# A change to a kernel

A Trainium2 kernel in raw Bass. Each change is traced through the code before it is run; then its result is given, and at the end why.

## The inputs

The reference program's inputs, by name, type and shape:

~~~text
x: float32 [6250, 128]
src: int32 [100000]
dst: int32 [100000]
L0_gnn_W: float32 [128, 128]
L0_gnn_att_src: float32 [8, 16]
L0_gnn_att_dst: float32 [8, 16]
L0_gnn_bias: float32 [128]
L0_gnn_bn_gamma: float32 [128]
L0_gnn_bn_beta: float32 [128]
L1_gnn_W: float32 [128, 128]
L1_gnn_b: float32 [128]
L1_gnn_gamma: float32 [128]
L1_gnn_beta: float32 [128]
L2_gnn_W_pre: float32 [256, 128]
L2_gnn_b_pre: float32 [128]
L2_gnn_W_post: float32 [1664, 128]
L2_gnn_b_post: float32 [128]
L2_gnn_W_lin: float32 [128, 128]
L2_gnn_b_lin: float32 [128]
L2_gnn_gamma: float32 [128]
L2_gnn_beta: float32 [128]
L3_gnn_W_l: float32 [128, 128]
L3_gnn_b_l: float32 [128]
L3_gnn_W_r: float32 [128, 128]
L3_gnn_b_r: float32 [128]
L3_gnn_att: float32 [128]
L3_gnn_bias: float32 [128]
~~~

## The kernel

This version passes the check below. Parts that the changes do not touch are left out, as marked.

~~~python
import concourse.bass as bass
from concourse import mybir
from contextlib import ExitStack
import math
F32, I32, BF16 = mybir.dt.float32, mybir.dt.int32, mybir.dt.bfloat16
ALU, ACT, AX = mybir.AluOpType, mybir.ActivationFunctionType, mybir.AxisListType
P = 128
D = 128
N = 6250
E = 100000
TILES = -(-N // P)
LAST = N - (TILES - 1) * P
CHUNKS = -(-E // P)
FULL = E // P
TAIL = E - FULL * P
GROUP = 8
GROUPS = -(-(CHUNKS + TILES - 1) // GROUP)
# ... lines 18 to 29 left out
PICKS = -(-CHUNKS // GROUP)
PICKED = PICKS * GROUP
RING = 16
# ... lines 33 to 37 left out
def whole_program_tensors(nc, ctx):
# ... lines 39 to 41 left out
    g["gathered"] = [ctx.enter_context(nc.semaphore(f"gathered{b}")) for b in range(4)]
    g["rows_gathered"] = [16 * IT, 0, 0, 0]
    g["picked"] = [ctx.enter_context(nc.semaphore(f"picked{r}")) for r in range(4)]
# ... lines 45 to 47 left out
    sb("ones", [P, P], F32)
    sb("mhalf", [P, P], F32)
    sb("loc", [P, SPAD], F32)
    sb("src_idx", [P, SPAD], I32)
    sb("chunk_src", [P, PICKED], I32)
    sb("rows", [65, SPAD], I32)
    g["tile_row"], g["slot_row"] = g["rows"][0:1, :], g["rows"][32:33, :]
    g["batch_row"] = g["rows"][64:65, 0:GROUPS]
    sb("rs_out", [P, TILES], F32)
    sb("cnt", [P, TILES], F32)
    sb("X", [P, TILES, D], F32)
    sb("end_idx", [P, TILES], I32)
    sb("norms", [P, 6], F32)
    sb("W0", [D, D + 2 * HEADS], F32)
    sb("b0", [D, 1], F32)
    sb("W1", [D, D], F32)
    sb("b1", [D, 1], F32)
    sb("W2", [D, 2 * D], F32)
    sb("b_pre", [P, D], F32)
    sb("WF", [P, PNA_PARTS, D], F32)
    sb("b_fused", [D, 1], F32)
    sb("W3", [D, 2 * D + 1], F32)
    sb("b3", [P, 2 * D + 1], F32)
    sb("att", [D, 1], F32)
    sb("bias3", [P, D], F32)
    for name, shape, dt in (
        ("step_rows", (CHUNKS + 2, 2 * P), I32),
        ("keys", (P + SPAD * P + P,), F32),
        ("row_loc", (SPAD * P,), BF16),
        ("row_start", (SPAD * P,), BF16),
        ("row_end", (SPAD * P,), BF16),
        ("row_first", (SPAD * P,), BF16),
        ("tab0", (TILES * P, D + HEADS), F32),
        ("tab1", (TILES * P, D), F32),
        ("tab2", (TILES * P, D), F32),
        ("tab3", (TILES * P, D + 1), F32),
        ("own2", (TILES * P, D), F32),
        ("ht2", (P, TILES * P), F32),
        ("ends2", ((STEPS + 1) * P, 2 * D), F32),
    ):
        g[name] = nc.dram_tensor("dr_" + name, shape, dt, kind="Internal").ap()
    return g
def wait(eng, sem, value):
    if isinstance(value, int) and value <= 0:
        return
    eng.wait_ge(sem, value)
def wait_alone(eng, sem, value, stood):
    if isinstance(value, int) and value <= 0:
        return
    eng.wait_ge(sem, value)
    if not isinstance(value, int):
        eng.sem_inc(stood, 1)
def in_groups_of_two(eng, body):
    body(0, 0, 0)
    body(1, 0, 1)
    with eng.Fori(1, GROUPS // 2) as i:
        body(2 * i, i, 0)
        body(2 * i + 1, i, 1)
def in_groups_of_four(eng, body):
    rounds = GROUPS // 4
    for b in range(4):
        body(b, 0, b)
    with eng.Fori(1, rounds - 1) as i:
        for b in range(4):
            body(4 * i + b, i, b)
    for b in range(4):
        body(4 * (rounds - 1) + b, rounds - 1, b)
def is_first(k):
    return isinstance(k, int) and k == 0
def is_last(k):
    return isinstance(k, int) and k == GROUPS - 1
def load_tiles(nc, engine, row, lo, n, top=TILES - 1):
    _, vals = nc.values_load_multi_w_load_instructions(
        row[0:1, bass.ds(lo, n)], engines=[engine], min_val=0, max_val=top,
        skip_runtime_bounds_check_because="the row is clamped to the last tile when it is built")
    return vals
def load_slots(nc, engine, g, lo):
    _, vals = nc.values_load_multi_w_load_instructions(
        g["slot_row"][:, bass.ds(lo, GROUP)], engines=[engine], min_val=0, max_val=RING * GROUP - 1,
        skip_runtime_bounds_check_because="the row holds the low bits of the chunks' numbers")
# ... lines 128 to 134 stand in the diff
        self.nc, self.g, self.prefix, self.all = nc, g, prefix, []
        self.held = ExitStack()
    def __call__(self, name):
        self.all.append(self.held.enter_context(self.nc.semaphore(self.prefix + name)))
        return self.all[-1]
    def retire(self):
        if self.g["retired"] is not None:
            self.g["retired"].held.close()
        self.g["retired"] = self
def clear_retired(g, sp):
    if g["retired"] is not None:
        for s in g["retired"].all:
            sp.sem_clear(s)
def build_steps(nc, g, x, src, dst, w, H0, XPA, lo_f, hi_f):
    with ExitStack() as ctx:
        def sb(name, shape, dt):
            return ctx.enter_context(nc.sbuf_tensor(name, shape, dt))
        sem = Semaphores(nc, g, "")
        CN = 3
        NCN = -(-TILES // CN)
        XCN = 4
        NC0 = D + 2 * HEADS
        RT = 2 * CN
        NRT = -(-TILES // RT)
        last_dst = sb("last_dst", [P, IT], I32)
        tail = sb("tail", [3, 2 * P], I32)
        fin = sb("fin", [P, IT], F32)
        big = sb("big", [P, IT], F32)
        itmp = sb("itmp", [P, IT], I32)
        iota_p = sb("iota_p", [P, IT], F32)
        iota_s = sb("iota_s", [P, SPAD], F32)
        ints = sb("ints", [P, SPAD], I32)
        intp = sb("intp", [P, IT], I32)
        before = sb("before", [P, IT, SPAD], BF16)
        ones_bf = sb("ones_bf", [P, P], BF16)
        tile_f = sb("tile_f", [1, SPAD], F32)
        chunk_f = sb("chunk_f", [P, IT], F32)
        chunk_i = sb("chunk_i", [P, IT], I32)
        tile_c = sb("tile_c", [P, IT], F32)
        edges = sb("edges", [P, IT, 2 * P], I32)
        ef = sb("ef", [P, IT, 2 * P], F32)
        locp = sb("locp", [P, IT, P], F32)
        v = sb("v", [P, IT, P], F32)
        v2 = sb("v2", [P, IT, P], F32)
        key = sb("key", [P, IT, P], F32)
        kprev = sb("kprev", [P, IT, P], F32)
        knext = sb("knext", [P, IT, P], F32)
        padrow = sb("padrow", [1, P], F32)
        b_loc = sb("b_loc", [P, IT, P], BF16)
        b_start = sb("b_start", [P, IT, P], BF16)
        b_end = sb("b_end", [P, IT, P], BF16)
        b_first = sb("b_first", [P, IT, P], BF16)
        carried = sb("carried", [P, IT], F32)
        carried_own = sb("carried_own", [P, IT], F32)
        by_chunk = sb("by_chunk", [P, IT, P], I32)
        by_chunk_f = sb("by_chunk_f", [P, IT, P], F32)
        slots = sb("slots", [33, SPAD], I32)
        ready = sb("ready", [65, GROUPS], I32)
        raw = sb("raw", [SRC_ROWS, SRC_COLS], I32)
        part = ints[0:SRC_ROWS, 0:SRC_COLS]
        row_stats = sb("row_stats", [P, TILES, 6], F32)
        row_mv = sb("row_mv", [P, TILES, 2], F32)
        rstd = sb("rstd", [P, TILES], F32)
        nmr = sb("nmr", [P, TILES], F32)
        HT = sb("HT", [P, 2, CN * P], F32)
        ps_c = ctx.enter_context(nc.psum_tensor("ps_c", [P, 2, 512], F32))
        ps_p = ctx.enter_context(nc.psum_tensor("ps_p", [P, 512], F32))
        ps_t = ctx.enter_context(nc.psum_tensor("ps_t", [P, 3, 512], F32))
        ps_o = ctx.enter_context(nc.psum_tensor("ps_o", [P, 512], F32))
        ps_n = ctx.enter_context(nc.psum_tensor("ps_n", [P, IT], F32))
        HALF = SPAD // 2
        WT = sb("WT", [P, P], F32)
        att01 = sb("att01", [P, 2], F32)
        first_of = sb("first_of", [P, HEADS], F32)
        own_head = sb("own_head", [P, HEADS], F32)
        AB = sb("AB", [P, 2 * HEADS], F32)
        first_loads = [
            (g["W0"][:, 0:D], w["L0_gnn_W"]),
            (att01[:, 0:1], w["L0_gnn_att_src"].rearrange("h (f o) -> (h f) o", o=1)),
            (att01[:, 1:2], w["L0_gnn_att_dst"].rearrange("h (f o) -> (h f) o", o=1)),
# ... lines 215 to 248 left out
        readied = sem("readied")
# ... lines 250 to 278 left out
        with nc.Block() as block:
            @block.gpsimd
            def _(pool):
# ... lines 282 to 306 left out
                for k in range(IT):
                    pool.indirect_dma_start(
                        out=edges[:, k, :], out_offset=None, in_=g["step_rows"][:, :],
                        in_offset=bass.IndirectOffsetOnAxis(ap=chunk_i[:, k:k + 1], axis=0)).then_inc(gathered, 16)
# ... lines 311 to 401 left out
            def _(dve):
                V = nc.vector
                n = [0]
                def step(ins):
                    n[0] += 1
                    ins.then_inc(v_done, 1)
                def then(ins):
                    step(ins)
                    dve.wait_ge(v_done, n[0])
                dve.wait_ge(setup, 12)
                def tell_apart():
                    dve.wait_ge(raw_in, 16)
                    V.tensor_single_scalar(part, raw[:], P - 1, op=ALU.bitwise_and).then_inc(split, 1)
                    dve.wait_ge(split, 1)
                    V.tensor_copy(lo_f[:], part).then_inc(split, 1)
                    dve.wait_ge(split, 2)
                    V.tensor_single_scalar(part, raw[:], 7, op=ALU.logical_shift_right).then_inc(split, 1)
                    dve.wait_ge(split, 3)
                    V.tensor_copy(hi_f[:], part).then_inc(split, 1)
                def row_statistics(i):
                    dve.wait_ge(x_in[root_tiles(i).start // (XCN * CN)], 16)
                    for t in range(root_tiles(i).start, root_tiles(i).stop):
                        ins = V.bn_stats(row_stats[:, t, :], g["X"][:, t, :])
                    ins.then_inc(n_stats, 1)
                    dve.wait_ge(n_stats, i + 1)
                    for t in range(root_tiles(i).start, root_tiles(i).stop):
                        ins = V.bn_aggr(row_mv[:, t, :], row_stats[:, t, :])
                    ins.then_inc(n_var, 1)
                def row_shift(i):
                    dve.wait_ge(n_root, i + 1)
                    V.scalar_tensor_tensor(nmr[:, root_tiles(i)], row_mv[:, root_tiles(i), 0], -1.0, rstd[:, root_tiles(i)],
                                           ALU.mult, ALU.mult).then_inc(n_shift, 1)
                V.tensor_copy(g["iota_row"][:], ints[:, 0:P]).then_inc(consts, 1)
                V.tensor_copy(iota_s[:], ints[:]).then_inc(consts, 1)
                V.tensor_copy(iota_p[:], intp[:]).then_inc(consts, 1)
                V.tensor_copy(g["iota_col"][:], intp[:, 0:1]).then_inc(consts, 1)
                dve.wait_ge(consts, 5)
                dve.wait_ge(first_in, 16 * len(first_loads))
                V.tensor_scalar(first_of[:], g["iota_row"][:, 0:HEADS], -float(HF), g["iota_col"][:], ALU.mult, ALU.add).then_inc(ab_done, 1)
                dve.wait_ge(ab_done, 1)
                V.tensor_scalar(own_head[:], first_of[:], 0.0, None, ALU.is_ge).then_inc(ab_done, 1)
                dve.wait_ge(ab_done, 2)
                V.scalar_tensor_tensor(own_head[:], first_of[:], float(HF), own_head[:], ALU.is_lt, ALU.mult).then_inc(ab_done, 1)
                dve.wait_ge(ab_done, 3)
                V.tensor_scalar(AB[:, 0:HEADS], own_head[:], att01[:, 0:1], None, ALU.mult)
                V.tensor_scalar(AB[:, HEADS:2 * HEADS], own_head[:], att01[:, 1:2], None, ALU.mult).then_inc(ab_done, 1)
                tell_apart()
                row_statistics(0)
                row_statistics(1)
                row_shift(0)
                dve.wait_ge(last_in, 48)
                then(V.tensor_single_scalar(itmp[:], last_dst[:], 7, op=ALU.logical_shift_right))
                then(V.tensor_tensor(fin[:], itmp[:], iota_p[:], ALU.add))
                then(V.tensor_scalar(big[:], iota_p[:], float(CHUNKS), 1e6, ALU.is_ge, ALU.mult))
                then(V.tensor_tensor(fin[:], fin[:], big[:], ALU.max))
                for k in range(IT):
                    ins = V.tensor_scalar(before[:, k, :], iota_s[:], fin[:, k:k + 1], None, ALU.is_gt)
                step(ins)
                row_shift(1)
                row_statistics(2)
                row_statistics(3)
                row_shift(2)
                dve.wait_ge(counted, 1)
                then(V.tensor_copy(chunk_f[:], ps_n[:]))
                then(V.tensor_copy(chunk_i[:], chunk_f[:]))
                row_shift(3)
                then(V.tensor_tensor(tile_c[:], iota_p[:], chunk_f[:], ALU.subtract))
                then(V.tensor_scalar(tile_c[:], tile_c[:], float(TILES - 1), float(P), ALU.min, ALU.mult))
                for h in range(2):
                    cols = slice(h * HALF, (h + 1) * HALF)
                    ins = V.tensor_tensor(tile_f[:, cols], iota_s[0:1, cols], ps_c[0:1, h, 0:HALF], ALU.subtract)
                then(ins)
                for h in range(2):
                    ins = V.tensor_copy(slots[32:33, h * HALF:(h + 1) * HALF], ps_c[32:33, h, 0:HALF])
                then(ins)
                V.tensor_scalar(g["tile_row"][:], tile_f[:], float(TILES - 1), None, ALU.min).then_inc(consts, 1)
                last_chunks = ps_c[64:65, :, 0:HALF].rearrange("o h (k s) -> o h k s", s=GROUP)[:, :, :, GROUP - 1]
                for h, width in enumerate((HALF // GROUP, GROUPS - HALF // GROUP)):
                    lo = h * (HALF // GROUP)
                    ins = V.tensor_scalar(ready[64:65, lo:lo + width], last_chunks[:, h, 0:width], float(GROUP), None, ALU.add)
                ins.then_inc(readied, 1)
# ... lines 483 to 489 stand in the diff
                then(V.tensor_copy(ef[:], edges[:]))
                row_shift(4)
                row_statistics(5)
                V_tile = tile_c[:].unsqueeze(2).to_broadcast([P, IT, P])
                V.tensor_tensor(locp[:], ef[:, :, P:2 * P], V_tile, ALU.subtract).then_inc(turned, 1)
                dve.wait_ge(turned, 1)
                V.tensor_scalar(v[:], locp[:], 0.0, None, ALU.is_ge).then_inc(turned, 1)
                dve.wait_ge(turned, 2)
                V.scalar_tensor_tensor(v2[:], locp[:], float(P), v[:], ALU.is_lt, ALU.mult).then_inc(turned, 1)
                row_shift(5)
                dve.wait_ge(turned, 3)
                then(V.scalar_tensor_tensor(locp[:], locp[:], 1.0, v2[:], ALU.add, ALU.mult))
                step(V.scalar_tensor_tensor(key[:], ef[:, :, P:2 * P], 1.0, v2[:], ALU.add, ALU.mult))
                row_statistics(6)
                step(V.tensor_scalar(b_loc[:], locp[:], -1.0, None, ALU.add))
                row_statistics(7)
                row_shift(6)
                row_statistics(8)
                row_shift(7)
                row_shift(8)
                def cols(k):
                    return slice(k * P, (k + 1) * P)
                for k in range(IT):
                    dve.wait_ge(edges_turned, k + 1)
                    wide = slice(k * P, min((k + 1) * P, PICKED))
                    V.tensor_copy(g["src_idx"][:, cols(k)], ps_c[:, k % 2, P:2 * P])
                    V.tensor_scalar(g["loc"][:, cols(k)], ps_c[:, k % 2, 0:P], -1.0, None, ALU.add)
                    V.tensor_copy(g["chunk_src"][:, wide], ps_c[:, k % 2, 2 * P:2 * P + wide.stop - wide.start]).then_inc(edges_taken, 1)
                dve.wait_ge(near_in, 32)
                V.tensor_tensor(carried[:], key[:, :, 0], kprev[:, :, 0], ALU.is_equal).then_inc(first_step, 1)
                dve.wait_ge(first_step, 1)
                V.scalar_tensor_tensor(carried_own[:], key[:, :, 0], 0.0, carried[:], ALU.is_gt, ALU.mult).then_inc(first_step, 1)
                V.tensor_tensor(v[:], key[:], key[:, :, 0:1].to_broadcast([P, IT, P]), ALU.is_equal).then_inc(first_step, 1)
                dve.wait_ge(first_step, 3)
                V.tensor_tensor(v[:], v[:], carried_own[:].unsqueeze(2).to_broadcast([P, IT, P]), ALU.mult).then_inc(first_step, 1)
                dve.wait_ge(first_step, 4)
                V.tensor_scalar(b_first[:], v[:], -1.0, BIG, ALU.add, ALU.mult).then_inc(first_step, 1)
                dve.wait_ge(first_step, 5)
                then(V.tensor_tensor(v[:], key[:], kprev[:], ALU.not_equal))
                step(V.tensor_scalar(b_start[:], v[:], -BIG, None, ALU.mult))
                then(V.tensor_tensor(v2[:], key[:], knext[:], ALU.not_equal))
                step(V.tensor_scalar(b_end[:], v2[:], -BIG, None, ALU.mult))
                then(V.tensor_tensor(key[:], locp[:], v2[:], ALU.mult))
                for k in range(IT):
                    dve.wait_ge(ends_turned, k + 1)
                    V.tensor_scalar(g["loc_end"][:, cols(k)], ps_c[:, k % 2, 3 * P:4 * P], -1.0, None, ALU.add).then_inc(ends_taken, 1)
                dve.wait_ge(ends_taken, IT)
                dve.wait_ge(edges_taken, IT)
                dve.wait_ge(split, 4)
            @block.tensor
            def _(pe):
                def count_chunks():
                    pe.wait_ge(v_done, 5)
                    for h in range(2):
                        for k in range(IT):
                            nc.tensor.matmul(ps_c[:, h, 0:HALF], ones_bf[:], before[:, k, h * HALF:(h + 1) * HALF],
                                             start=(k == 0), stop=(k == IT - 1))
                    for s in range(IT):
                        for k in range(IT):
                            ins = nc.tensor.matmul(ps_n[:, s:s + 1], before[:, k, s * P:(s + 1) * P], ones_bf[:, 0:1],
                                                   start=(k == 0), stop=(k == IT - 1))
                    ins.then_inc(counted, 1)
                def turn_rows(j):
                    pe.wait_ge(n_rows, j + 1)
                    wait(pe, n_ht, j - 1)
                    for u in range(own_width(j)):
                        ins = nc.tensor.transpose(ps_t[:, j % 2, u * P:(u + 1) * P], H0[:, j * CN + u, :], g["eye"][:])
                    ins.then_inc(n_turned, 1)
                def project(j):
                    pe.wait_ge(n_ht, j + 1)
                    wait(pe, n_xpa, j - 1)
                    for u in range(own_width(j)):
                        ins = nc.tensor.matmul((ps_p, ps_o)[j % 2][:, u * NC0:(u + 1) * NC0], HT[:, j % 2, u * P:(u + 1) * P],
                                               g["W0"][:], start=True, stop=True)
                    ins.then_inc(n_product, 1)
                pe.wait_ge(first_in, 16 * len(first_loads))
                pe.wait_ge(consts, 5)
                nc.tensor.transpose(ps_t[:, 0, 0:P], g["W0"][:, 0:D], g["eye"][:]).then_inc(w_turned, 1)
                count_chunks()
                pe.wait_ge(ab_done, 4)
# ... lines 570 to 580 left out
                for j in range(NCN + 1):
# ... lines 582 to 585 left out
                    if 10 <= j < 14:
                        if j == 10:
                            pe.wait_ge(v_done, 13)
                            pe.wait_ge(readied, 4)
# ... lines 590 to 599 left out
class ResidualNorm:
    def __init__(self, nc, g, ctx, name, norm, ch, products, rows_ring, residual=True):
# ... lines 602 to 604 left out
        def sb(n, shape, dt=F32):
            return ctx.enter_context(nc.sbuf_tensor(name + n, shape, dt))
# ... lines 607 to 661 left out
        V = self.nc.vector
# ... lines 663 to 696 left out
        V = self.nc.vector
# ... lines 698 to 749 left out
def gather_step(g, pool, table, out, step, gathered):
    pool.indirect_dma_start(out=out, out_offset=None, in_=table,
                            in_offset=bass.IndirectOffsetOnAxis(ap=g["src_idx"][:, step:step + 1], axis=0)).then_inc(gathered, 16)
def onehot_rows(nodes, loc, k):
    return (nodes[:].unsqueeze(1).to_broadcast([P, GROUP, P]),
            loc[:, bass.ds(k * GROUP, GROUP)].unsqueeze(2).to_broadcast([P, GROUP, P]))
def gat_pass(nc, g, table, XPA, ACC, lo_f, hi_f):
# ... lines 757 to 761 left out
    with ExitStack() as ctx:
        def sb(n, shape, dt=F32):
            return ctx.enter_context(nc.sbuf_tensor("e_" + n, shape, dt))
        def ps(n, shape):
            return ctx.enter_context(nc.psum_tensor("e_" + n, shape, F32))
# ... lines 767 to 808 left out
        before, beyond = ET[0:ROWS, 192:193], ET[0:ROWS, 200:201]
# ... lines 810 to 862 left out
        with nc.Block() as block:
# ... lines 864 to 891 left out
            def _(sp):
                clear_retired(g, sp)
                def body(k, i, b):
                    c = b % 2
                    wait(sp, st_done, k - 1)
                    sp.dma_start(LR[:, c, :], g["row_loc"][bass.ds(k * SLOTS, SLOTS)].partition_broadcast(P)).then_inc(locrow_in[c], 16)
# ... lines 898 to 902 left out
                    for t, row in ((MS, "row_start"), (ME, "row_end"), (MF, "row_first")):
                        steps = g[row][bass.ds(k * SLOTS, SLOTS)].rearrange("(s e) -> s e", e=P)
# ... lines 905 to 907 left out
            def _(act):
# ... lines 909 to 916 left out
                def squares(k, b, steps):
                    if steps[0] == 0:
                        nc.scalar.copy(LOC[:, b, :], g["loc"][:, bass.ds(k * GROUP, GROUP)]).then_inc(loc_in, 1)
# ... lines 920 to 932 left out
                def whole_steps(k, b):
                    wait_alone(act, beyond_done, k - 1, stood)
                    nc.scalar.copy(passed[:, b % 2].rearrange("o d (h s) -> o d h s", h=heads),
                                   whole[:, bass.ds(k, 1)].rearrange("o k d s -> o (k d) s").unsqueeze(2).to_broadcast([1, 2, heads, GROUP])
# ... lines 937 to 959 left out
            def _(dve):
# ... lines 961 to 987 left out
                def edge_scores(k, i, b):
                    dve.wait_ge(gathered[b], base[b] + 16 * GROUP * (i + 1))
                    dve.wait_ge(dp_done, k + 1)
                    V.tensor_reduce(out=Z[:], in_=dp.rearrange("p s c h -> p s h c"), op=ALU.add, axis=AX.X).then_inc(summed, 1)
# ... lines 992 to 1004 left out
                def over_steps(k, b):
# ... lines 1006 to 1013 left out
                    V.scalar_tensor_tensor(row_f[:, :, 0], from_f[:, :, GROUP - 1], last_of[:, bass.ds(k, 1)], ends_last,
# ... lines 1015 to 1025 left out
                def differences(k, b):
# ... lines 1027 to 1029 left out
                    V.tensor_tensor(RH[:, p, :, WC:AC], stab.rearrange("p h s -> p s h"),
                                    has[:, bass.ds(k * GROUP, GROUP)].unsqueeze(2).to_broadcast([P, GROUP, heads]), ALU.mult)
# ... lines 1032 to 1040 left out
                def factors_of_nodes(k):
                    dve.wait_ge(factors_done, k + 1)
                    V.tensor_scalar(R[:], factors, others[:, bass.ds(k, 1)], None, ALU.max).then_inc(r_done, 1)
                def tiles_of(k):
                    return load_tiles(nc, mybir.EngineType.DVE, g["tile_row"], k * GROUP, GROUP)
                def rescale(k, tiles):
                    dve.wait_ge(r_done, k + 1)
                    dve.wait_ge(acc_done, CHANGES * k + 1)
                    for cols in (slice(0, D), slice(D, WC)):
                        rows = ACC[:, bass.ds(tiles[0], 1), cols].rearrange("p o (h f) -> p (o h) f", h=heads)
                        V.tensor_tensor(rows, rows, R[:].unsqueeze(2).to_broadcast([P, heads, rows.shape[2]]),
                                        ALU.mult).then_inc(acc_done, 1)
                def add(k, tiles, steps):
                    for s in steps:
                        dst = ACC[:, bass.ds(tiles[s], 1), :].rearrange("p o c -> p (o c)")
# ... lines 1056 to 1059 left out
                def sources_apart(k):
                    wait(dve, counted, k)
                    cols = bass.ds(k * COUNTED, COUNTED)
# ... lines 1063 to 1097 left out
            def _(pe):
                def tiles_of(k):
                    return load_tiles(nc, mybir.EngineType.PE, g["tile_row"], k * GROUP, GROUP)
                def destinations(k, b, tiles):
                    pe.wait_ge(st_done, k + 1)
                    wait(pe, summed, 2 * k - 1 if not is_first(k) else 0)
                    for s, t in enumerate(tiles):
                        ins = nc.tensor.matmul(dp[:, s], ST[:, b % 2, s * P:(s + 1) * P],
                                               split[:, bass.ds(t, 1)].rearrange("p o c h -> p (o c h)"), start=True, stop=True)
# ... lines 1107 to 1178 left out
def gatv2_pass(nc, g, table, minus_xr, ACC, att):
    AC = D + 1
    HALF = GROUP // 2
    with ExitStack() as ctx:
        def sb(n, shape, dt=F32):
            return ctx.enter_context(nc.sbuf_tensor("v_" + n, shape, dt))
# ... lines 1185 to 1219 left out
        last_row, before = ROWS[0:1, 160:160 + GROUP], ROWS[0:GROUP, 192:193]
# ... lines 1221 to 1263 left out
        with nc.Block() as block:
# ... lines 1265 to 1289 left out
            def _(sp):
# ... lines 1291 to 1297 left out
                def body(k, i, b):
                    c = b % 2
                    wait(sp, st_done, k - 1)
                    sp.dma_start(LR[:, c, :], g["row_loc"][bass.ds(k * SLOTS, SLOTS)].partition_broadcast(P)).then_inc(locrow_in[c], 16)
                    wait(sp, drop_done, k - 1)
                    for t, row in ((MS, "row_start"), (ME, "row_end"), (MF, "row_first")):
                        sp.dma_start(t[:, c, :], g[row][bass.ds(k * SLOTS, SLOTS)].rearrange("(s e) -> s e", e=P)).then_inc(masks_in[c], 16)
# ... lines 1305 to 1359 left out
            def _(dve):
# ... lines 1361 to 1399 left out
                def over_steps(k, i, b):
# ... lines 1401 to 1407 left out
                    V.tensor_tensor_scan(out=state[:, lo + 1:lo + 1 + GROUP], data0=whole[:, bass.ds(k * GROUP, GROUP)], data1=last_row,
# ... lines 1409 to 1420 left out
                def factors_of_nodes(k, b):
                    dve.wait_ge(pw_done, k + 1)
                    V.tensor_tensor(R[:, b % 2, :], PW[:, GROUP:2 * GROUP], others[:, bass.ds(k * GROUP, GROUP)], ALU.max).then_inc(r_done, 1)
                def tiles_of(k):
                    return load_tiles(nc, mybir.EngineType.DVE, g["tile_row"], k * GROUP, GROUP)
                def add(k, b, tiles, steps):
# ... lines 1427 to 1431 left out
                    for s in steps:
                        dst = ACC[:, bass.ds(tiles[s], 1), :].rearrange("p o c -> p (o c)")
# ... lines 1434 to 1465 left out
            def _(pe):
                def tiles_of(k):
                    return load_tiles(nc, mybir.EngineType.PE, g["tile_row"], k * GROUP, GROUP)
                def destinations(k, b, tiles, h):
# ... lines 1470 to 1473 left out
                    for s in range(HALF):
                        step = h * HALF + s
                        for part in range(3):
                            ins = nc.tensor.matmul(NX[:, s * P:(s + 1) * P],
                                                   XR[:, bass.ds(tiles[step], 1), part, :].rearrange("p o d -> p (o d)"),
# ... lines 1479 to 1511 left out
                        pe.wait_ge(s_done, k + 1)
                    for s in steps:
                        if s % 3 == 0:
                            wait(pe, acc_done, PARTS + GROUP * (k - 1) + min(s + 3, GROUP) if not is_first(k) else 0)
                        pe.wait_ge(rh_done, GROUP * k + s + 1)
                        nc.tensor.matmul(OUT[:, s // 3, (s % 3) * AC:(s % 3 + 1) * AC], S[:, b % 2, s, :], RH[:, s, :],
                                         start=True, stop=True).then_inc(mm_done, 1)
                for h in range(2):
                    ins = nc.tensor.matmul(OUT[:, h, 0:SPAD // 2], g["ones"][0:1, :], g["loc"][0:1, h * SPAD // 2:(h + 1) * SPAD // 2],
                                           start=True, stop=True)
                ins.then_inc(step_nodes, 1)
                tiles = tiles_of(0)
                pe.wait_ge(start, 6)
                for h in range(2):
                    destinations(0, 0, tiles, h)
                    turn(0, 0, 0, h)
                edge_scores(0)
                tiles = tiles_of(1)
                destinations(1, 1, tiles, 0)
                turn(1, 0, 1, 0)
                def body(k, i, b):
                    nxt, then = (k + 1, i + (b + 1) // 4, (b + 1) % 4), (k + 2, i + (b + 2) // 4, (b + 2) % 4)
                    if not is_last(k):
                        tiles = tiles_of(k + 1)
                    step_scores(k)
                    if not is_first(k):
                        sums(k - 1, b + 1, range(0, 3))
                    last_of_steps(k)
                    if not is_last(k):
                        destinations(k + 1, b + 1, tiles, 1)
                        turn(*nxt, 1)
                    before_steps(k, b)
                    if not is_first(k):
                        sums(k - 1, b + 1, range(3, GROUP))
                    if not (isinstance(k, int) and k >= GROUPS - 2):
                        tiles = tiles_of(k + 2)
                        turn(*then, 0)
                    turn_weights(k)
                    if not is_last(k):
                        edge_scores(k + 1)
                    if not (isinstance(k, int) and k >= GROUPS - 2):
                        destinations(k + 2, b, tiles, 0)
                in_groups_of_four(pe, body)
                sums(GROUPS - 1, GROUPS - 1, range(GROUP))
        sem.retire()
        for b in range(4):
            g["rows_gathered"][b] += 16 * GROUP * (GROUPS // 4)
def sum_pass(nc, g, table, ACC, w):
    name = "s_"
    AC = D + 1
    PER = 3
    LAG = -(-(TILES - 1) // GROUP)
    with ExitStack() as ctx:
        sem = Semaphores(nc, g, name)
        G = ctx.enter_context(nc.sbuf_tensor(name + "G", [P, RING * GROUP, AC], F32))
        S = ctx.enter_context(nc.sbuf_tensor(name + "S", [P, 2, GROUP, P], F32))
        OUT = ctx.enter_context(nc.psum_tensor(name + "OUT", [P, 2, 3, 512], F32))
        NODES = ctx.enter_context(nc.psum_tensor(name + "NODES", [P, P], F32))
        FUSED = ctx.enter_context(nc.psum_tensor(name + "FUSED", [P, 512], F32))
        WL = ctx.enter_context(nc.sbuf_tensor(name + "WL", [P, D], F32))
        WT = ctx.enter_context(nc.sbuf_tensor(name + "WT", [P, 4, P], F32))
        b_post = ctx.enter_context(nc.sbuf_tensor(name + "b_post", [P, 1], F32))
        b_lin = ctx.enter_context(nc.sbuf_tensor(name + "b_lin", [P, 1], F32))
        b_l = ctx.enter_context(nc.sbuf_tensor(name + "b_l", [P, 1], F32))
        BATCHES = -(-PNA_PARTS // 4)
        picked = g["picked"]
        weights_in = sem("weights_in")
        w_turned = sem("w_turned")
        wt_in = sem("wt_in")
        w_product = sem("w_product")
        w_done = sem("w_done")
        landed = sem("landed")
        start = sem("start")
        nodes_in = sem("nodes_in")
        s_done = sem("s_done")
        mm_done = sem("mm_done")
        acc_done = sem("acc_done")
        def batch(q):
            return range(4 * q, min(4 * (q + 1), PNA_PARTS))
        with nc.Block() as block:
# ... lines 1592 to 1602 stand in the diff
                                     (b_lin[:], w["L2_gnn_b_lin"].unsqueeze(1)), (b_l[:], w["L3_gnn_b_l"].unsqueeze(1))):
                    act.dma_start(tile, weight).then_inc(weights_in, 16)
                for q in range(BATCHES):
                    width = len(batch(q))
                    turned = width + (1 if q == BATCHES - 1 else 0)
                    act.wait_ge(w_turned, q + 1)
                    nc.scalar.copy(WT[:, 0:turned, :], FUSED[:, 0:turned * P].rearrange("p (u n) -> p u n", n=P)).then_inc(wt_in, 1)
                    act.wait_ge(w_product, q + 1)
                    if q == BATCHES - 1:
                        nc.scalar.activation(g["W3"][:, D:D + 1], FUSED[:, 4 * P - 3:4 * P - 2], ACT.Copy, scale=SLOPE)
                        nc.scalar.activation(g["b3"][:, D:D + 1], FUSED[:, 4 * P - 2:4 * P - 1], ACT.Copy, scale=SLOPE)
                        nc.scalar.activation(g["b_fused"][:], FUSED[:, 4 * P - 1:4 * P], ACT.Identity, bias=b_lin[:])
                    nc.scalar.copy(g["WF"][:, batch(q).start:batch(q).stop, :], FUSED[:, 0:width * D].rearrange("p (u d) -> p u d", d=D)).then_inc(w_done, 1)
                act.wait_ge(w_done, BATCHES)
# ... lines 1617 to 1624 stand in the diff
                V = nc.vector
                def add(k, b):
                    tiles = load_tiles(nc, mybir.EngineType.DVE, g["tile_row"], k * GROUP, GROUP)
                    dve.wait_ge(mm_done, k + 1)
                    for s, t in enumerate(tiles):
                        dst = ACC[:, bass.ds(t, 1), :].rearrange("p o c -> p (o c)")
                        dve.wait_ge(acc_done, k * GROUP + 1 + s)
                        V.tensor_tensor(dst, dst, OUT[:, b, s // PER, (s % PER) * AC:(s % PER + 1) * AC],
                                        ALU.add).then_inc(acc_done, 1)
                V.memset(G[:, :, D:AC], 1.0).then_inc(start, 1)
                V.memset(ACC[:], 0.0).then_inc(acc_done, 1)
                V.tensor_copy(NODES[:], g["iota_row"][:]).then_inc(nodes_in, 1)
                dve.wait_ge(nodes_in, 1)
                def body(k, i, b):
                    wait(dve, mm_done, k - 1)
                    V.tensor_tensor(S[:, b], *onehot_rows(NODES, g["loc"], k), ALU.is_equal).then_inc(s_done, 1)
                    if not (isinstance(k, int) and k == 0):
                        add(k - 1, 1 - b)
                in_groups_of_two(dve, body)
                add(GROUPS - 1, 1)
                dve.wait_ge(acc_done, GROUP * GROUPS + 1)
            @block.tensor
            def _(pe):
                pe.wait_ge(weights_in, 16 * 4)
                for q in range(BATCHES):
                    wait(pe, w_done, q)
                    for u, k in enumerate(batch(q)):
                        ins = nc.tensor.transpose(FUSED[:, u * P:(u + 1) * P], g["WF"][:, k, :], g["eye"][:])
                    if q == BATCHES - 1:
                        ins = nc.tensor.transpose(FUSED[:, len(batch(q)) * P:(len(batch(q)) + 1) * P], g["W3"][:, 0:D], g["eye"][:])
                    ins.then_inc(w_turned, 1)
                    pe.wait_ge(wt_in, q + 1)
                    for u in range(len(batch(q))):
                        ins = nc.tensor.matmul(FUSED[:, u * D:(u + 1) * D], WT[:, u, :], WL[:], start=True, stop=True)
                    if q == BATCHES - 1:
                        nc.tensor.matmul(FUSED[:, 4 * P - 3:4 * P - 2], WT[:, len(batch(q)), :], g["att"][:], start=True, stop=True)
                        nc.tensor.matmul(FUSED[:, 4 * P - 2:4 * P - 1], b_l[:].to_broadcast([D, P]), g["att"][:], start=True, stop=True)
                        ins = nc.tensor.matmul(FUSED[:, 4 * P - 1:4 * P], WL[:], b_post[:], start=True, stop=True)
                    ins.then_inc(w_product, 1)
                pe.wait_ge(start, 1)
                def body(k, i, b):
                    slots = load_slots(nc, mybir.EngineType.PE, g, k * GROUP)
                    batches = load_batches(nc, mybir.EngineType.PE, g, k)
                    wait(pe, acc_done, 1 + GROUP * (k - 1) if not isinstance(k, int) or k >= 2 else 0)
                    pe.wait_ge(s_done, k + 1)
                    pe.wait_ge(landed, batches)
                    for s, slot in enumerate(slots):
                        ins = nc.tensor.matmul(OUT[:, b, s // PER, (s % PER) * AC:(s % PER + 1) * AC], S[:, b, s, :],
                                               G[:, bass.ds(slot, 1), :].rearrange("p o c -> p (o c)"), start=True, stop=True)
                    ins.then_inc(mm_done, 1)
                in_groups_of_two(pe, body)
        sem.retire()
def moments_pass(nc, g, table, extremes, ACC):
    name = "m_"
    Q = 4
    PAIRS = GROUP // 2
    with ExitStack() as ctx:
        def sb(n, shape, dt=F32):
            return ctx.enter_context(nc.sbuf_tensor(name + n, shape, dt))
        sem = Semaphores(nc, g, name)
        G = sb("G", [P, Q, GROUP, D])
        SQ = sb("SQ", [P, 2, GROUP, D])
        S = sb("S", [P, 2, GROUP, P])
        MS = sb("MS", [P, 4, SLOTS], BF16)
        MN = sb("MN", [P, 2, SLOTS], BF16)
        XT = sb("XT", [P, 2, 2, SLOTS])
        XB = sb("XB", [P, 2, PAIRS, 2, 2 * D])
        zero = sb("zero", [P, 2 * D])
        LOC = sb("LOC", [P, 2, GROUP])
        APART = sb("APART", [P, GROUP, P], BF16)
        GT = ctx.enter_context(nc.psum_tensor(name + "GT", [P, SLOTS], F32))
        BK = ctx.enter_context(nc.psum_tensor(name + "BK", [P, 2, 512], F32))
        OUT = ctx.enter_context(nc.psum_tensor(name + "OUT", [P, 3, 512], F32))
        UPTO = ctx.enter_context(nc.psum_tensor(name + "UPTO", [P, 2, 3, TILES], F32))
        whole = sb("whole", [P, TILES], I32)
        digits_i = sb("digits_i", [P, 3, TILES], I32)
        digits = sb("digits", [P, 3, TILES], BF16)
        not_later = sb("not_later", [P, P], BF16)
        all_ones = sb("all_ones", [P, P], BF16)
        sums_f = sb("sums_f", [P, 2, TILES])
# ... lines 1705 to 1728 left out
        with nc.Block() as block:
# ... lines 1730 to 1750 left out
            def _(sp):
                clear_retired(g, sp)
                rows = extremes.rearrange("(s p) c -> p s c", p=P)
                def masks(k, b):
                    sp.dma_start(MS[:, b, :], g["row_start"][bass.ds(k * SLOTS, SLOTS)].partition_broadcast(P)).then_inc(masks_in[b], 16)
                def body(k, i, b):
# ... lines 1757 to 1759 left out
                    for q in range(PAIRS):
                        sp.wait_ge(xb_done, PAIRS * k + q + 1)
                        sp.dma_start(rows[:, bass.ds(k * GROUP + 2 * q + 1, 2), :], XB[:, b % 2, q]).then_inc(stored[b % 2][q], 16)
# ... lines 1763 to 1772 left out
            def _(act):
# ... lines 1774 to 1787 left out
                def onehots(k, b):
                    nc.scalar.copy(LOC[:, b % 2, :], g["loc"][:, bass.ds(k * GROUP, GROUP)]).then_inc(loc_in, 1)
# ... lines 1790 to 1809 left out
            def _(dve):
# ... lines 1811 to 1813 left out
                def add(k, tiles, pairs):
                    for q in pairs:
                        dve.wait_ge(pair_done, PAIRS * k + q + 1)
                        for s in (2 * q, 2 * q + 1):
                            dst = ACC[:, bass.ds(tiles[s], 1), :].rearrange("p o c -> p (o c)")
# ... lines 1819 to 1824 left out
                def rows_of_ends():
# ... lines 1826 to 1830 left out
                    V.tensor_scalar(digits_i[:, 1, :], whole[:], 6, 63, ALU.logical_shift_right, ALU.bitwise_and)
                    c.then(V.tensor_single_scalar(digits_i[:, 2, :], whole[:], 12, op=ALU.logical_shift_right))
# ... lines 1833 to 1917 left out
def gat_to_gcn(nc, g, ACC, XPA, H0):
    with ExitStack() as ctx:
        def sb(n, shape):
            return ctx.enter_context(nc.sbuf_tensor("f0_" + n, shape, F32))
# ... lines 1922 to 2020 left out
def gcn_to_pna(nc, g, ACC):
    with ExitStack() as ctx:
        def sb(n, shape, dt=F32):
            return ctx.enter_context(nc.sbuf_tensor("f1_" + n, shape, dt))
# ... lines 2025 to 2141 left out
def pna_to_gatv2(nc, g, ACC, XR):
    CP = 3
    RING = 5
    PARTS = 13
    URING = 3
    with ExitStack() as ctx:
        def sb(n, shape, dt=F32):
            return ctx.enter_context(nc.sbuf_tensor("f2_" + n, shape, dt))
# ... lines 2150 to 2187 left out
        with nc.Block() as block:
            @block.gpsimd
            def _(pool):
                for j in range(st.n):
                    if j >= RING:
                        pool.wait_ge(p_turned, upto[j - RING])
                    for u in range(st.width(j)):
                        t = j * CP + u
                        pool.indirect_dma_start(out=LH[:, j % RING, u].rearrange("p m d -> p (m d)"), out_offset=None, in_=g["ends2"][:, :],
                                                in_offset=bass.IndirectOffsetOnAxis(ap=g["end_idx"][:, t:t + 1], axis=0)).then_inc(lh_in[j % RING], 16)
# ... lines 2198 to 2484 left out
~~~

## The check

Each version is built for the chip and then run in the instruction-level simulator with its race detector on. The run must end, and the outputs must be finite and agree with the reference within bounds. A version can fail by a data race, a semaphore race, a deadlock, NaN or inf, wrong values, a read of memory that it has not written, or a refusal by the build. The simulator fills memory that was never written with NaN and refuses most reads of bytes that still belong to an earlier tile.

## Change 1, to the kernel above

~~~diff
--- before.py
+++ after.py
@@ -128,7 +128,7 @@
     return vals
 def load_batches(nc, engine, g, k):
     _, vals = nc.values_load_multi_w_load_instructions(
-        g["batch_row"][:, bass.ds(k, 1)], engines=[engine], min_val=1, max_val=PICKS)
+        g["batch_row"][:, bass.ds(k, 1)], engines=[engine], min_val=GROUP, max_val=PICKED)
     return vals[0]
 class Semaphores:
     def __init__(self, nc, g, prefix):
@@ -483,7 +483,7 @@
                 row_statistics(4)
                 dve.wait_ge(readied, 1)
                 V.tensor_single_scalar(g["slot_row"], slots[32:33, :], RING * GROUP - 1, op=ALU.bitwise_and).then_inc(readied, 1)
-                V.tensor_single_scalar(g["batch_row"], ready[64:65], 3, op=ALU.logical_shift_right).then_inc(readied, 1)
+                V.tensor_scalar(g["batch_row"], ready[64:65], 3, 3, ALU.logical_shift_right, ALU.logical_shift_left).then_inc(readied, 1)
                 dve.wait_ge(by_chunk_in, 16 * 3)
                 V.tensor_copy(by_chunk_f[:], by_chunk[:]).then_inc(readied, 1)
                 dve.wait_ge(gathered, 16 * IT)
@@ -1592,11 +1592,11 @@
             @block.gpsimd
             def _(pool):
                 for j in range(PICKS):
-                    wait(pool, picked[j % 4], 16 * GROUP * (j // 4))
                     wait(pool, mm_done, j - RING + LAG + 1 if j >= RING else 0)
                     for c in range(j * GROUP, (j + 1) * GROUP):
+                        wait(pool, landed, c - 3)
                         pool.indirect_dma_start(out=G[:, c % (RING * GROUP), 0:D], out_offset=None, in_=table[:, :],
-                                                in_offset=bass.IndirectOffsetOnAxis(ap=g["chunk_src"][:, c:c + 1], axis=0)).then_inc(picked[j % 4], 16)
+                                                in_offset=bass.IndirectOffsetOnAxis(ap=g["chunk_src"][:, c:c + 1], axis=0)).then_inc(picked[c % 4], 16)
             @block.scalar
             def _(act):
                 for tile, weight in ((WL[:], w["L2_gnn_W_lin"]), (b_post[:], w["L2_gnn_b_post"].unsqueeze(1)),
@@ -1617,8 +1617,8 @@
             @block.sync
             def _(sp):
                 clear_retired(g, sp)
-                for j in range(PICKS):
-                    sp.wait_ge(picked[j % 4], 16 * GROUP * (j // 4 + 1))
+                for c in range(PICKED):
+                    sp.wait_ge(picked[c % 4], 16 * (c // 4 + 1))
                     sp.sem_inc(landed, 1)
             @block.vector
             def _(dve):
~~~

### Trace

1. The hunks, in order.
 - `load_batches`: the bounds go from 1..PICKS to GROUP..PICKED.
 - `build_steps`, DVE: `batch_row` is now shifted right by 3, then left by 3, in one `tensor_scalar` from `ready[64:65]`.
 - `sum_pass`, pool: the wait on `picked[j % 4]` per batch goes; `wait(pool, landed, c - 3)` comes per chunk, and the increment moves to `picked[c % 4]`.
 - `sum_pass`, sync: the loop runs over PICKED chunks, with one `sem_inc(landed, 1)` each.

2. Constants. CHUNKS = 782 and TILES = 49. GROUPS = ceil(830/8) = 104, PICKS = 98, PICKED = 784, RING = 16, and LAG = ceil(48/8) = 6.

3. Is the bound right? `ready` is the last chunk number of a group plus 8. For chunk 0 the old value was 8 >> 3 = 1; the new one is 8. For chunk 400 it was 408 >> 3 = 51, now 408. For chunk 781 it was 789 >> 3 = 98, now 784. Every value is 8 times the old one, so the old range 1..98 maps onto 8..784, which is what `min_val=GROUP, max_val=PICKED` states. The unit is now chunks, and `landed` counts chunks too.

4. Is the new `tensor_scalar` legal? Input and output are I32, both start at partition 64, and both lie in SBUF. Both operations are logical shifts. The kernel already pairs integer operations this way: `V.tensor_scalar(digits_i[:, 1, :], whole[:], 6, 63, ALU.logical_shift_right, ALU.bitwise_and)`. The Trainium skill's page on DVE scalar operands and raw-bit mode says that logical shifts are exact on the 32-bit lane and immediates stay raw there. Values below 1024 lose nothing.

5. Is `ready` written before that read, and is the count on `readied` kept? `ins.then_inc(readied, 1)` follows the last write to `ready`, and `dve.wait_ge(readied, 1)` stands before the shift. The replaced instruction still increments by 1, so PE's `pe.wait_ge(readied, 4)` counts the same increments.

6. Pool by hand. For c = 0..3 the wait values are -3..0, which `wait` skips; each DMA goes to its own semaphore, `picked[0]` to `picked[3]`. For c = 4 the wait is landed >= 1, and the DMA is the second on `picked[0]`. Sync has by then passed `wait_ge(picked[0], 16)`. For c = 400 the wait is landed >= 397, so sync has passed chunk 396, which is `picked[0]` at 16 * 100 = 1600. For c = 783 the wait is landed >= 780, covering chunk 779 on `picked[3]`.

7. Can two DMAs in flight share a semaphore? Chunk c + 4 needs landed >= c + 1, and sync increments in chunk order, so chunk c has fully arrived. At sync's wait for 16 * (c // 4 + 1), no later DMA on that semaphore has been issued. This meets the warning of the Trainium skill's DMA page about one semaphore per transfer in flight: here there are four semaphores and at most four transfers.

8. Does out-of-order completion spoil `landed`? Chunk 5 may arrive before chunk 4, but sync waits for `picked[0]` >= 32 before `picked[1]` >= 32. The count therefore covers a prefix, and sync alone increments it. PE's `pe.wait_ge(landed, batches)` with 408 guarantees chunks 0..407.

9. Is a ring slot overwritten early? Batch j replaces batch j - 16. Its last chunk, 8(j-16)+7, can be used up to step 8(j-16)+55, in group j - 10. `wait(pool, mm_done, j - RING + LAG + 1 ...)` asks for j - 9, so group j - 10 is done. That line precedes all eight DMAs of the batch.

10. Is there a cycle? Batch 16 waits for mm_done >= 7, that is, groups 0..6. Group 6 ends at step 55, so its chunk is at most 55 and its need at most 56. Pool has by then issued 128 chunks. Sync needs only completions and never waits on PE. For j = 97 the wait is for 88 groups, needing at most 704 of 776 issued. The per-chunk wait concerns chunks four earlier, already issued. No cycle forms.

11. Ends. 784 is 4 * 196, so each `picked` ends at 3136 and sync's last waits reach 3136; no DMA outlives the block unobserved. No printed line after `sum_pass` uses `picked`; unprinted lines are not judged. `landed` is registered through `sem("landed")`, so it is retired as before.

12. Weighing. No fault was met. The riskiest access is the second DMA on a `picked` semaphore, issued without pool's own wait on it; `wait(pool, landed, c - 3)` closes it through sync's ordered waits. The forecast is a pass, with shorter gather overlap as the only visible effect.

Verdict before the run: it passes the check (chance of passing: 91 in 100).

### Result

The version passed the check. It also gave the right result on a Trainium2 chip.

## Why change 1 passed

A near version failed with a semaphore race:

~~~text
SemaphoreRace: SP (I-12443) waits for semaphore $104 picked0 >= 16, which can be met by Pool (I-9079) (incremented it to 16) and also by Pool (I-9085) (incremented it to 48): on hardware the wait may pass after either.
~~~

From that version to this one:

~~~diff
--- before.py
+++ after.py
@@ -1593,10 +1593,9 @@
             def _(pool):
                 for j in range(PICKS):
-                    wait(pool, picked[j % 4], 16 * GROUP * (j // 4))
                     wait(pool, mm_done, j - RING + LAG + 1 if j >= RING else 0)
                     for c in range(j * GROUP, (j + 1) * GROUP):
-                        wait(pool, landed, c - 2)
+                        wait(pool, landed, c - 3)
                         pool.indirect_dma_start(out=G[:, c % (RING * GROUP), 0:D], out_offset=None, in_=table[:, :],
-                                                in_offset=bass.IndirectOffsetOnAxis(ap=g["chunk_src"][:, c:c + 1], axis=0)).then_inc(picked[j % 4], 16)
+                                                in_offset=bass.IndirectOffsetOnAxis(ap=g["chunk_src"][:, c:c + 1], axis=0)).then_inc(picked[c % 4], 16)
             @block.scalar
             def _(act):
@@ -1620,6 +1619,5 @@
                 clear_retired(g, sp)
                 for c in range(PICKED):
-                    j = c // GROUP
-                    sp.wait_ge(picked[j % 4], 16 * (GROUP * (j // 4) + c % GROUP + 1))
+                    sp.wait_ge(picked[c % 4], 16 * (c // 4 + 1))
                     sp.sem_inc(landed, 1)
             @block.vector
~~~

The place to break was the completion count: several gathers in flight on one semaphore. The DMA page states the rule: sixteen engines finish independently, and two DMAs in flight on one semaphore let a wait pass before the earlier one has landed; it asks for one semaphore per in-flight slot.

The near version incremented `picked[j % 4]`, so a batch's eight gathers shared one semaphore, while `wait(pool, landed, c - 2)` let three be in flight. SP's wait for `picked0 >= 16` could then be met by the increment to 16 or, as the message says, by a later Pool increment to 48. That is 3 * 16, the third gather.

In the passing version `.then_inc(picked[c % 4], 16)` gives neighbouring chunks different semaphores. The next gather on the same one is c + 4, and `wait(pool, landed, c - 3)` holds it until `landed` >= c + 1. SP reaches that only after `sp.wait_ge(picked[c % 4], 16 * (c // 4 + 1))` for chunk c. Four gathers may be in flight, each alone on its semaphore.

PE's `pe.wait_ge(landed, batches)` remains sound because SP counts chunks in order and `batch_row` now holds 8 times the old batch number.

The trace in hindsight. The forecast was right. Step 7 decided it: same-semaphore gathers are four chunks apart and chunk c + 4 needs `landed` >= c + 1. Step 3 recounts: 408 and 784 are 8 * 51 and 8 * 98. Step 11 recounts: 16 * 196 = 3136. Step 10's need of at most 704 rests on group 87 ending at step 703, and 776 chunks are issued before batch 97. Step 11 left the later use of `picked` in unprinted lines open; the pass settles that for the check, and the chip run gave the right result. Step 12's "shorter gather overlap" as a visible effect is a guess about timing, not run.

To carry over. When completion is counted per DMA instead of per batch, check that the issue-side wait keeps any two DMAs on one semaphore from being in flight together: the semaphore index must rotate at least as far as the allowed number in flight.
